# A change to a kernel

A Trainium2 kernel in raw Bass. Each change is traced through the code before it is run; then its result is given, and at the end why.

## The inputs

From the reference program:

~~~python
kernel_name = 'mk_perceiver_d2_seqx_r4_be23e5'
~~~

The reference program's inputs, by name, type and shape:

~~~text
x: float32 [32, 32, 256]
ctx_1024: float32 [32, 257, 256]
L0_xattn_w_q: float32 [256, 256]
L0_xattn_w_k: float32 [256, 256]
L0_xattn_w_v: float32 [256, 256]
L0_xattn_w_o: float32 [256, 256]
L0_xattn_b_o: float32 [256]
L0_attn_norm_w: float32 [256]
L0_attn_W_in: float32 [1024, 256]
L0_attn_conv_w: float32 [512, 1, 4]
L0_attn_conv_b: float32 [512]
L0_attn_W_x: float32 [192, 512]
L0_attn_W_dt: float32 [512, 64]
L0_attn_b_dt: float32 [512]
L0_attn_A_log: float32 [512, 64]
L0_attn_Dp: float32 [512]
L0_attn_W_out: float32 [256, 512]
L0_ffn_g1: float32 [256]
L0_ffn_g2: float32 [256]
L0_ffn_Wq: float32 [256, 256]
L0_ffn_Wkc: float32 [64, 256]
L0_ffn_Wvc: float32 [64, 256]
L0_ffn_Wo: float32 [256, 256]
L0_ffn_Wr: float32 [8, 256]
L0_ffn_expert_bias: float32 [8]
L0_ffn_sW1: float32 [256, 256]
L0_ffn_sW2: float32 [256, 256]
L0_ffn_sW3: float32 [256, 256]
L0_ffn_eW1: float32 [8, 256, 256]
L0_ffn_eW2: float32 [8, 256, 256]
L0_ffn_eW3: float32 [8, 256, 256]
L1_attn_Wq: float32 [256, 256]
L1_attn_Wk: float32 [256, 256]
L1_attn_Wv: float32 [256, 256]
L1_attn_conv_q: float32 [256, 4]
L1_attn_conv_k: float32 [256, 4]
L1_attn_conv_v: float32 [256, 4]
L1_attn_W_init: float32 [1, 16, 16, 16]
L1_attn_ln_gamma: float32 [16]
L1_attn_ln_beta: float32 [16]
L1_attn_Wg: float32 [256, 256]
L1_attn_Wo: float32 [256, 256]
L1_ffn_gate_w: float32 [256, 8]
L1_ffn_gate_b: float32 [8]
L1_ffn_w1: float32 [8, 256, 512]
L1_ffn_b1: float32 [8, 512]
L1_ffn_w2: float32 [8, 512, 256]
L1_ffn_b2: float32 [8, 256]
~~~

## The kernel

This version passes the check below. Parts that the changes do not touch are left out, as marked.

~~~python
from contextlib import ExitStack
import concourse.bass as bass
import numpy as np
from concourse import mybir
ALU = mybir.AluOpType
ACT = mybir.ActivationFunctionType
AX = mybir.AxisListType
F32 = mybir.dt.float32
BF16 = mybir.dt.bfloat16
U32 = mybir.dt.uint32
P = 128
B = 32
# ... lines 13 to 23 left out
DI = 512
IC = DI // P
NS = 64
# ... lines 27 to 38 left out
SHARED = ([(0, f"slot_ctx{j}", f"x_ctx{j}", 16 * (B // 2)) for j in range(2)]
         + [(0, "tile_qblk", "x_qblk", DC * B), (0, "tile_norm", "x_norm", B), (0, "tile_rec", "x_rec", B)]
         + [(0, "once_1", "x_vl", 1), (0, "once_2", "x_vlast", 1)]
         + [(1, "once_3", "m_ea", 1), (1, "once_4", "m_eat", 1), (1, "once_5", "m_eaev", 1)]
# ... lines 43 to 50 left out
         + [(stage, f"both_{n}", name, events) for n, (name, events, later) in enumerate(
             (("m_lus", 124, "d_vT"), ("m_ln", 4, "d_choice"), ("m_alt", 1, "d_bw"), ("m_alev", 1, "d_least")))
# ... lines 53 to 78 left out
    def at(self, name, n):
        return self[name], self.base.get(name, (name, 0))[1] + n
class Chain:
    def __init__(self, eng, sem):
        self.eng, self.sem, self.n = eng, sem, 0
    def link(self, ins):
        self.n += 1
        ins.then_inc(self.sem, 1)
        self.eng.wait_ge(self.sem, self.n)
# ... lines 88 to 92 left out
def build(nc, A, out, first=0, last=5):
    ctx = ExitStack()
    with ctx:
        S = Sems(nc, ctx, first)
        ar = ctx.enter_context(nc.sbuf_tensor("arena", [P, 51 * 1024], F32))
        ps = ctx.enter_context(nc.psum_tensor("ps", [P, 8, HALF], F32))
        dist = nc.dram_tensor("dist", (3, T, 87), F32, kind="Internal").ap()
        def view(off, *shape):
            n = int(np.prod(shape))
            v = ar[:, off:off + n]
            if len(shape) == 1:
                return v
            names = "abcd"[:len(shape)]
            return v.rearrange(f"p ({' '.join(names)}) -> p {' '.join(names)}", **dict(zip(names, shape)))
        def bview(off, *shape):
            n = int(np.prod(shape))
            v = ar[:, off:off + (n + 1) // 2].bitcast(BF16)
            if len(shape) == 1:
                return v
            names = "abcd"[:len(shape)]
            return v.rearrange(f"p ({' '.join(names)}) -> p {' '.join(names)}", **dict(zip(names, shape)))
        K = 1024
        xT = view(0, DC, T)
        CONST = 44 * K
        EXTRA = 46 * K + 64
        ident = view(CONST, P)
# ... lines 119 to 122 left out
        identb = bview(CONST + 428, P)
# ... lines 124 to 148 left out
        def norm_pe(pe, name, src, sq, rms=False):
# ... lines 150 to 163 left out
            for h in range(NH):
                pe.wait_ge(*S.at(f"{name}_rec", h + 1))
                for t in range(4 * h, 4 * h + 4):
                    mm = nc.tensor.transpose(ps[:, 2 + h, (t % 4) * P:(t % 4 + 1) * P],
                                             n_r[:, t:t + 1].broadcast_to([P, P]), ident)
# ... lines 169 to 181 left out
        def norm_dve(ch, name, src, xc, dst, rms=False, gain=None):
            dve = ch.eng
            if not rms:
                for h in range(NH):
                    dve.wait_ge(*S.at(f"{name}_mean", h + 1))
                    sl = slice(h * HALF, (h + 1) * HALF)
                    nc.vector.tensor_tensor(xc[:, :, sl], src[:, :, sl],
                                            ps[:, h:h + 1, :].broadcast_to([P, DC, HALF]),
                                            ALU.subtract).then_inc(S[f"{name}_xc"], 1)
# ... lines 191 to 194 left out
            for h in range(NH):
                dve.wait_ge(*S.at(f"{name}_bc", h + 1))
                sl = slice(h * HALF, (h + 1) * HALF)
# ... lines 198 to 207 left out
        x0 = dict(
            wq=view(20 * K, DC, D), wk=view(20 * K + 512, DC, D), wv=view(21 * K, DC, D), wo=view(21 * K + 512, DC, D),
            bo=view(22 * K, DC),
            slope=bview(22 * K + 16, 4, P), pos=bview(22 * K + 16 + 256, SK + 1),
# ... lines 212 to 226 left out
        def x_load(sp):
            load(sp, "ld_const", (ident, A["c_ident"]), (mean_w, A["c_mean"]), (hmask, A["c_hmask"]),
# ... lines 229 to 243 left out
        def x_pe(pe):
# ... lines 245 to 272 left out
            def scores(b, j):
# ... lines 274 to 277 left out
                for c in range(DC):
                    for k in range(2):
                        g, r = 2 * c + k, slice(64 * k, 64 * k + 64)
                        nc.tensor.matmul(ps[:, g, 0:SK], x0["qb"][j][r, g * P:(g + 1) * P], x0["kT"][j][r, c, :],
                                         start=True, stop=False)
                    for k in range(2):
                        g, r = 2 * c + k, slice(64 * k, 64 * k + 6)
# ... lines 285 to 287 left out
            def tail(b, j):
                pe.wait_ge(*S.at("x_norm", b + 1))
                for t in range(2):
                    for g in range(4):
                        mm = nc.tensor.transpose(ps[:, 4 + t, g * P:(g + 1) * P],
                                                 x0["p"][j][:, g, t * P:(t + 1) * P], ident)
# ... lines 294 to 332 left out
        def x_act(act):
            act.wait_ge(*S.at("ld_const", dma_n["ld_const"]))
            norm_act(act, "xn", Xn, Xo, 0)
            def keys(b, j):
                act.wait_ge(*S.at("x_k", b + 1))
                nc.scalar.copy(x0["kT"][j], ps[:, 4:6, 0:SK]).then_inc(S["x_kev"], 1)
# ... lines 339 to 344 left out
            def turned(b):
                act.wait_ge(*S.at("x_pt", 2 * b + 1))
                act.wait_ge(*S.at("x_or", b + 1))
                nc.scalar.copy(x0["pT"][:, 0, :], ps[:, 4, :]).then_inc(S["x_pt0ev"], 1)
# ... lines 349 to 362 left out
        def x_dve(ch):
# ... lines 364 to 373 left out
            ch.link(nc.vector.tensor_reduce(x0["par"], hmask.rearrange("p (a i) -> p i a", i=2), AX.X, ALU.add))
            nc.vector.tensor_copy(x0["vl"].rearrange("p c b -> p (c b)"), ps[:, 0, 0:DC * B]).then_inc(S["x_vlast"], 1)
            for r in (slice(0, 6), slice(64, 70)):
# ... lines 377 to 414 left out
            values(B - 1, 1)
            maxima(B - 1, 1)
            outs(B - 2)
            sums(B - 1, 1)
            dve.wait_ge(*S.at("x_norm", B))
            for g in range(4):
                nc.vector.tensor_tensor(x0["spread"][:, g], x0["plast"][:, g, :].unsqueeze(2).broadcast_to([P, B, L]),
                                        x0["own"].unsqueeze(1).broadcast_to([P, B, L]), ALU.mult).then_inc(S["x_spread"], 1)
            outs(B - 1)
            dve.wait_ge(*S.at("x_vlast", 1))
            for g in range(4):
                c, h = g // 2, g % 2
                dve.wait_ge(*S.at("x_last", g + 1))
                ch.link(nc.vector.tensor_tensor(
                    half(x0["last"], c, h).rearrange("p (b q) -> p b q", q=L),
                    ps[:, 4 + g, :].rearrange("p (b q) -> p b q", q=L),
                    x0["vl"][:, c, h * (B // NH):(h + 1) * (B // NH)].unsqueeze(2).broadcast_to([P, B // NH, L]), ALU.mult))
                nc.vector.tensor_tensor(half(Xo, c, h), half(Xo, c, h), half(x0["last"], c, h),
                                        ALU.add).then_inc(S["x_whole"], 1)
            for g in range(4):
                m, h = g // 2, g % 2
                dve.wait_ge(*S.at("xw_mm", g + 1))
                ch.link(nc.vector.scalar_tensor_tensor(out=half(xT, m, h), in0=ps[:, g, :], scalar=x0["bo"][:, m:m + 1],
                                                       in1=half(xT, m, h), op0=ALU.add, op1=ALU.add))
        def x_pool(pool):
            pool.wait_ge(*S.at("ld_const", dma_n["ld_const"]))
            pool.wait_ge(*S.at("xq_ev_d", 4))
            def qblk(b, j):
                if not isinstance(b, int) or b >= 2:
                    pool.wait_ge(*S.at("x_s", b - 1))
                for c in range(DC):
                    nc.gpsimd.tensor_tensor(
                        x0["qb"][j][:, c * 256:(c + 1) * 256].rearrange("p (h q) -> p h q", h=HPC),
                        Xq[:, c, bass.ds(b * L, L)].unsqueeze(1).broadcast_to([P, HPC, L]),
                        hmask.unsqueeze(2).broadcast_to([P, HPC, L]), ALU.mult).then_inc(S["x_qblk"], 1)
            def normed(b, j):
                pool.wait_ge(*S.at("x_rec", b + 1))
                nc.gpsimd.tensor_tensor(x0["plast"][:, :, bass.ds(b, 1)], x0["p"][j][:, :, SK - 1:SK],
                                        x0["st"][j][:, 2, :].unsqueeze(2), ALU.mult)
                nc.gpsimd.tensor_tensor(x0["p"][j][:, :, 0:SK - 1], x0["p"][j][:, :, 0:SK - 1],
                                        x0["st"][j][:, 2, :].unsqueeze(2).broadcast_to([P, 4, SK - 1]),
                                        ALU.mult).then_inc(S["x_norm"], 1)
            qblk(0, 0)
            qblk(1, 1)
            normed(0, 0)
            with pool.Fori(0, B // 2 - 1) as i:
                b = 2 * i
                qblk(b + 2, 0)
                normed(b + 1, 1)
                qblk(b + 3, 1)
                normed(b + 2, 0)
            normed(B - 1, 1)
        m_xm = view(6 * K, IC, T)
        m_z = view(10 * K, IC, T)
        m_u = view(14 * K, IC, T)
        m_dt = view(24 * K, T)
        m_delta = view(18 * K, TT, DI)
        m_du = view(22 * K, TT, DI)
        m_e = view(26 * K, TT, DI)
        m_p = view(30 * K, TT, DI)
        m_wx = view(22 * K, IC, 5 * 64)
        m_wdt = view(23 * K + 512, DI)
        m_win = view(42 * K, DC, 2 * DI)
        SM = CONST + 512
        m_wout = view(SM, IC, D)
        m_a = view(SM + 1024, IC, NS)
        m_cw = view(SM + 1280, IC, KW)
        m_cb1, m_dp, m_nw = (view(SM + 1296 + 4 * n, IC) for n in range(3))
        m_diag = view(EXTRA, IC, KW, P)
        SEQS = 2
        PAIRS = B // SEQS
        GROUPS = 4
        GP = PAIRS // GROUPS
        TAIL = EXTRA + 2048
        m_C = view(TAIL, PAIRS * L * SEQS + 32)
        m_EA = view(TAIL + 1056, DI)
# ... lines 491 to 500 stand in the diff
        m_blk = view(2 * K, 2, CH, SEQS, NS)
        m_row = view(34 * K, 2, CH, DI)
        m_h = view(6 * K, 2, 2, 2, DI)
        m_xa = view(26 * K, 2, 2, 2, DI)
        YS = 16
        m_ys = view(30 * K, 2, DI)
        m_yt = view(18 * K, TT, DI)
        m_yg = view(22 * K, IC, T)
        STEPS = GROUPS * L
        SHARE = 256
        def rated(n):
            return n < STEPS and n % L > 0
        m_order = [("r", 1), ("l", 1)]
        for n in range(STEPS):
            m_order += [("d0", n)] + [("r", n + 2)] * rated(n + 2) + [("d1", n)] + [("l", n + 2)] * rated(n + 2)
        m_pos = {x: k for k, x in enumerate(m_order)}
        m_used = {x: k + 1 for k, x in enumerate(x for x in m_order if x[0] != "l")}
        m_turn = {x[1]: k for k, x in enumerate(x for x in m_order if x[0] == "r")}
        m_rows = nc.dram_tensor("m_rows", (2, B, L, DI), F32, kind="Internal").ap()
        m_bd = nc.dram_tensor("m_bd", (B, L, NS), F32, kind="Internal").ap()
        m_yd = nc.dram_tensor("m_yd", (B, L // 16, 16, DI), F32, kind="Internal").ap()
        def strided(v, r):
            return v[r:P:32]
        def m_load(sp):
            sp.wait_ge(*S.at("mn_in", 1))
            load(sp, "ld_m1", (m_nw[:, 0:DC], A["L0_attn_norm_w"]), (m_win, A["L0_attn_W_in"]))
            load(sp, "ld_m0", (m_cw, A["L0_attn_conv_w"]))
            load(sp, "ld_m", (m_cb1, A["L0_attn_conv_b"]), (m_dp, A["L0_attn_Dp"]),
                 (m_a, A["L0_attn_A_log"]), (m_wx, A["L0_attn_W_x"]), (m_wdt[0:64], A["L0_attn_W_dt"]),
                 (m_wout, A["L0_attn_W_out"]))
            with nc.allow_non_contiguous_dma(reason="the bias as one row"):
                load(sp, "ld_mb", (m_wdt[64:65].rearrange("p (c q) -> p c q", c=IC),
                                   A["L0_attn_b_dt"].rearrange("q c -> c q").unsqueeze(0)))
            def keep_b(h):
                sp.wait_ge(*S.at("m_bev", h + 1))
                sp.dma_start(m_bd[16 * h:16 * h + 16].rearrange("(q s) t n -> (s t) q n", s=4),
                             m_Btok[:, 4 * h:4 * h + 4]).then_inc(S[f"m_st{h}"], 16)
            def keep_row(ty, q):
                if ty == 0 and q % 2:
                    sp.wait_ge(*S.at("m_ln", q // 2 + 1))
                else:
                    sp.wait_ge(*S.at(("m_delta", "m_dudone")[ty], q + 1))
                src = m_du if ty else m_p if q % 2 else m_delta
                sp.dma_start(m_rows[ty, 4 * q:4 * q + 4].rearrange("s t d -> (s t) d"),
                             src[:, q, :]).then_inc(S[f"m_st{q // 4}"], 16)
            def chunk(c):
                g, k, buf = c // NCH, c % NCH, c % 2
                if c == 0:
                    sp.wait_ge(*S.at("m_blk0", 2))
                if c >= 2:
                    sp.wait_ge(*S.at("m_fill", m_pos["d1", CH * (c - 2) + CH - 1] + 1))
                for s in range(SEQS):
                    for ty in range(2):
                        src = m_rows[ty, 8 * g:8 * g + 8, CH * k:CH * k + CH].rearrange("(j s) t d -> s j (t d)", s=SEQS)[s]
                        sp.dma_start(strided(m_row[:, buf].rearrange("p t d -> p (t d)"), 2 * ty + s),
                                     src).then_inc(S[f"m_row{buf}"], 16)
                    src = m_bd[8 * g:8 * g + 8, CH * k:CH * k + CH].rearrange("(j s) t n -> s j t n", s=SEQS)[s]
                    dst = strided(m_blk[:, buf, :, s, :], 2 + s)
                    sp.dma_start(dst, src).then_inc(S[f"m_blk{buf + 1}"], 16)
            def y_keep(v):
                sp.wait_ge(*S.at("m_yev", v + 1))
                for j in range(GP):
                    for z in range(SEQS):
                        sp.dma_start(m_yd[8 * (v // 2) + 2 * j + z, v % 2],
                                     m_ys[32 * j + z:32 * j + 32:2, v % 2]).then_inc(S[f"m_yk{v % 2}"], 16)
            def y_back(g):
                for buf in range(2):
                    sp.wait_ge(*S.at(f"m_yk{buf}", 128 * (g + 1)))
                for q in (2 * g, 2 * g + 1):
                    sp.dma_start(m_yt[:, q, :], m_yd[4 * q:4 * q + 4].rearrange("s a t d -> (s a t) d"))\
                        .then_inc(S[f"m_yb{g // 2}"], 16)
            for h in range(NH):
                keep_b(h)
                for q in range(4 * h, 4 * h + 4):
                    keep_row(0, q)
                for q in range(4 * h, 4 * h + 4):
                    keep_row(1, q)
                if h == 0:
                    sp.wait_ge(*S.at("m_st0", 144))
                    sp.wait_ge(*S.at("mr_out", 4))
                    sp.wait_ge(*S.at("m_xused", 1))
                    chunk(0)
                    chunk(1)
            sp.wait_ge(*S.at("m_st1", 144))
            for c in range(2, GROUPS * NCH):
                chunk(c)
                if c % 2 == 0 and c >= 4:
                    y_keep((c - 4) // 2)
                    if c % 4 == 2:
                        y_back((c - 6) // 4)
            y_keep(2 * GROUPS - 2)
            y_keep(2 * GROUPS - 1)
            y_back(GROUPS - 1)
        def ring(n):
            return 2 * (n % 3)
        def bank_of(h, i):
            return 4 * h + (i + 3) % 4
        def m_pe(pe):
            norm_pe(pe, "mn", xT, U[2])
            norm_pe(pe, "mr", U[1], U[2], rms=True)
            pe.wait_ge(*S.at("mr_out", 4))
            pe.wait_ge(*S.at("ld_m1", dma_n["ld_m1"]))
            dense_pe(pe, "mi", [(P, [(m_win[:, k, m * P:(m + 1) * P], half(U[2], k, h)) for k in range(DC)])
                                for h in range(NH) for m in range(IC)], "d" * 8, list(range(8)))
            def product(bank, rows, pairs, done):
                for k, (lhsT, rhs) in enumerate(pairs):
                    mm = nc.tensor.matmul(ps[0:rows, bank, :], lhsT, rhs, start=(k == 0), stop=(k == len(pairs) - 1))
                mm.then_inc(S[done], 1)
            pe.wait_ge(*S.at("m_taps", IC * KW))
            for h in range(NH):
# ... lines 611 to 616 stand in the diff
                        mm = nc.tensor.matmul(y3[:, :, s:], m_diag[:, c, KW - 1 - s, :], x3[:, :, :L - s],
                                              start=(s == 0), stop=(s == KW - 1), skip_group_check=True)
                    mm.then_inc(S["mc_mm"], 1)
# ... lines 620 to 625 stand in the diff
                    for k in range(IC):
                        mm = nc.tensor.matmul(ps[:, IC * h + 2, i * NS:(i + 1) * NS], m_u[:, k, q * P:(q + 1) * P],
                                              m_wx[:, k, 64:128], start=(k == 0), stop=(k == IC - 1))
                mm.then_inc(S["m_bmm"], 1)
                pe.wait_ge(*S.at("m_dtev", h + 1))
                pe.wait_ge(*S.at("ld_mb", 16))
                pe.wait_ge(*S.at("m_zero", 3))
                for i in range(4):
                    q = 4 * h + i
                    if i == 2:
                        pe.wait_ge(*S.at("m_cev", 2 * h + 2))
                    if i == 3:
                        pe.wait_ge(*S.at("m_bev", h + 1))
                    nc.tensor.matmul(ps[:, bank_of(h, i), :], m_dt[0:65, q * P:(q + 1) * P], m_wdt[0:65],
                                     start=True, stop=True).then_inc(S["md_mm"], 1)
            for h in range(NH):
                for i in range(4):
                    q = 4 * h + i
                    pe.wait_ge(*S.at("md_ev", 2 * q + 2))
                    for c in range(IC):
                        mm = nc.tensor.transpose(ps[:, bank_of(h, i), c * P:(c + 1) * P], m_u[:, c, q * P:(q + 1) * P], ident)
                    mm.then_inc(S["mu_mm"], 1)
            for h in range(NH):
                for i in range(4):
                    if h == 0:
                        pe.wait_ge(*S.at("m_dudone", i + 1))
                    else:
# ... lines 653 to 669 stand in the diff
            pe.wait_ge(*S.at("m_selok", 1))
            def room(x):
                k = m_pos[x]
                if k >= 3:
                    gone = m_order[k - 3]
                    if gone[0] == "l":
                        pe.wait_ge(*S.at("m_lus", m_turn[gone[1]] + 1))
                    else:
                        pe.wait_ge(*S.at("m_use", m_used[gone]))
                return ring(k)
            def spread(bank, weights, n, u, start=True):
                for jj in range(2):
                    r = slice(32 * (2 * u + jj), 32 * (2 * u + jj) + 32)
                    mm = nc.tensor.matmul(ps[:, bank + jj, :], weights[r], m_row[r, n // CH % 2, n % CH, :],
                                          start=start, stop=True)
                mm.then_inc(S["m_fill"], 1)
            sel = m_sel.rearrange("p s n -> p (s n)")
            def rates(n):
                arrived(n)
# ... lines 689 to 697 stand in the diff
                spread(room((f"d{u}", n)), m_blk[:, n // CH % 2, n % CH].rearrange("p s n -> p (s n)"), n, u)
            came = set()
            def arrived(n):
                c = n // CH
                if c not in came:
                    came.add(c)
                    pe.wait_ge(*S.at(f"m_row{c % 2}", 64 * (c // 2 + 1)))
                    pe.wait_ge(*S.at(f"m_blk{c % 2 + 1}", 32 * (c // 2 + 1)))
            def read_out(n):
                v, k = n // YS, n % YS
                rows = 2 * (YS - k)
                pe.wait_ge(*S.at("m_use", m_used["d1", n]))
                if k == 0 and v >= 2:
                    pe.wait_ge(*S.at("m_yev", v - 1))
                for u in range(2):
                    for jj in range(2):
                        j = 2 * u + jj
                        o = FRONT + ((GP * (n // L) + j) * L + n % L) * SEQS + 2
                        mm = nc.tensor.matmul(ps[32 * j:32 * j + rows, 6 + v % 2, :], m_C[:, o - rows:o],
                                              m_h[:, u, n % 2, jj, :], start=True, stop=True)
                mm.then_inc(S["m_y"], 1)
            rates(1)
            logs(1)
            for n in range(STEPS):
                drive(n, 0)
                if n:
                    read_out(n - 1)
                if rated(n + 2):
                    rates(n + 2)
                drive(n, 1)
                if rated(n + 2):
                    logs(n + 2)
            read_out(STEPS - 1)
            pe.wait_ge(*S.at("m_use", len(m_used)))
            pe.wait_ge(*S.at("m_yev", 2 * GROUPS))
            for h in range(NH):
                pe.wait_ge(*S.at(f"m_yb{h}", 64))
                for c in range(IC):
                    for i in range(4):
                        mm = nc.tensor.matmul(ps[:, 4 * h + c, i * P:(i + 1) * P], m_yt[:, 4 * h + i, c * P:(c + 1) * P],
                                              m_back.rearrange("p a b -> p (a b)"), start=True, stop=True)
                    mm.then_inc(S["m_yT"], 1)
            for h in range(NH):
                pe.wait_ge(*S.at("m_gate", 2 * h + 2))
                for m in range(DC):
                    product(2 * h + m, P, [(m_wout[:, k, m * P:(m + 1) * P], half(m_yg, k, h)) for k in range(IC)],
                            "mo_mm")
        def m_act(act):
            act.wait_ge(*S.at("ld_m0", dma_n["ld_m0"]))
            for c in range(IC):
                for j in range(KW):
                    nc.scalar.activation(m_diag[:, c, j, :], ident, ACT.Copy,
                                         scale=m_cw[:, c, j:j + 1]).then_inc(S["m_taps"], 1)
            norm_act(act, "mn", U[1], U[2], 0)
            act.wait_ge(*S.at("mn_out", 2))
            norm_act(act, "mr", U[1], U[2], 1, rms=True)
            act.wait_ge(*S.at("ld_m", dma_n["ld_m"]))
            nc.scalar.activation(m_a2, m_a.unsqueeze(2).broadcast_to([P, IC, SEQS, NS]), ACT.Exp).then_inc(S["m_ea"], 1)
            act.wait_ge(*S.at("m_zero", 3))
            for h in range(NH):
                for c in range(IC):
                    g = IC * h + c
                    act.wait_ge(*S.at("mc_mm", g + 1))
                    nc.scalar.activation(half(m_u, c, h), ps[:, g, :], ACT.Silu,
# ... lines 762 to 767 stand in the diff
                    r = slice(NS * s, NS * s + NS)
                    nc.scalar.copy(m_C[r, FRONT + h * per * L * SEQS:FRONT + (h + 1) * per * L * SEQS]
# ... lines 770 to 775 stand in the diff
                    q = 4 * h + i
                    act.wait_ge(*S.at("md_mm", q + 1))
                    nc.scalar.activation(m_delta[:, q, :], ps[:, bank_of(h, i), :], ACT.Relu).then_inc(S["md_ev"], 1)
                    nc.scalar.activation(m_e[:, q, :], ps[:, bank_of(h, i), :], ACT.Abs).then_inc(S["md_ev"], 1)
                act.wait_ge(*S.at("md_ev", 8 * h + 8))
                nc.scalar.activation(m_e[:, 4 * h:4 * h + 4], m_e[:, 4 * h:4 * h + 4], ACT.Exp, scale=-1.0).then_inc(S["m_e"], 1)
            def logged(h):
                for q in (4 * h + 1, 4 * h + 3):
                    act.wait_ge(*S.at("m_delta", q + 1))
                    nc.scalar.activation(m_p[:, q, :], m_delta[:, q, :], ACT.Ln, bias=m_tiny[:, 0:1]).then_inc(S["m_ln"], 1)
            logged(0)
            for h in range(NH):
# ... lines 788 to 797 stand in the diff
                nc.scalar.activation(m_xa[:, 0, n % 2], m_xa[:, 0, n % 2], ACT.Exp, scale=-1.0).then_inc(S["m_dec"], 1)
            def decay_log(n):
                act.wait_ge(*S.at("m_fill", m_pos["l", n] + 1))
                if n >= 2:
                    act.wait_ge(*S.at("m_use", m_used["d1", n - 2]))
                bank = ring(m_pos["l", n])
                nc.scalar.activation(m_xa[:, 1, n % 2], ps[:, bank:bank + 2, :], ACT.Exp).then_inc(S["m_lus"], 1)
                act.wait_ge(*S.at("m_lus", m_turn[n] + 1))
                nc.scalar.activation(m_xa[:, 1, n % 2], m_xa[:, 1, n % 2], ACT.Exp, scale=-1.0).then_inc(S["m_dec"], 1)
            def keep(v):
                act.wait_ge(*S.at("m_y", YS * v + YS))
                if v >= 2:
                    act.wait_ge(*S.at(f"m_yk{v % 2}", 128 * (v // 2)))
                nc.scalar.copy(m_ys[:, v % 2], ps[:, 6 + v % 2, :]).then_inc(S["m_yev"], 1)
            decay(1)
            decay_log(1)
            for n in range(STEPS):
                if rated(n + 2):
                    decay(n + 2)
                    decay_log(n + 2)
                if n % YS == 1 and n > YS:
                    keep(n // YS - 1)
            keep(2 * GROUPS - 1)
        LOG1P = (1.0, -0.49999982118, 0.33332559466, -0.24987269938, 0.19890744985, -0.16105680168,
                 0.12418411672, -0.08244141191, 0.04147793353, -0.01340739243, 0.00203021383)
        def m_dve(ch):
            dve = ch.eng
            norm_dve(ch, "mn", xT, U[1], U[1])
            signal("mr_in")
            dve.wait_ge(*S.at("ld_m1", dma_n["ld_m1"]))
            norm_dve(ch, "mr", None, U[1], U[2], rms=True, gain=m_nw)
            signal("m_xused")
            for g in range(8):
                dve.wait_ge(*S.at("mi_mm", g + 1))
                nc.vector.tensor_copy(half(m_xm, g % IC, g // IC), ps[:, g, :]).then_inc(S["mi_ev_d"], 1)
            two = view(CONST + 1856, SEQS)
            ch.link(nc.vector.tensor_reduce(two, ident.rearrange("p (j r) -> p r j", r=32)[:, 0:SEQS, :], AX.X, ALU.add))
            for z in range(SEQS):
# ... lines 836 to 841 stand in the diff
                ch.link(nc.vector.tensor_scalar(p, e, LOG1P[-1], None, ALU.mult))
                for k in range(len(LOG1P) - 2, 0, -1):
                    ch.link(nc.vector.scalar_tensor_tensor(out=p, in0=p, scalar=LOG1P[k], in1=e,
                                                           op0=ALU.add, op1=ALU.mult))
                nc.vector.scalar_tensor_tensor(out=p, in0=p, scalar=LOG1P[0], in1=e,
                                               op0=ALU.add, op1=ALU.mult).then_inc(S["m_log"], 1)
                for q in range(4 * h, 4 * h + 4):
                    dve.wait_ge(*S.at("m_delta", q + 1))
                    dve.wait_ge(*S.at("mu_mm", q + 1))
                    nc.vector.tensor_tensor(m_du[:, q, :], m_delta[:, q, :], ps[:, bank_of(h, q % 4), :],
                                            ALU.mult).then_inc(S["m_dudone"], 1)
            def flat(v):
                return v.rearrange("p j d -> p (j d)")
            def rate(n):
                bank = ring(m_pos["r", n])
                dve.wait_ge(*S.at("m_fill", m_pos["r", n] + 1))
                if n >= 2:
                    dve.wait_ge(*S.at("m_use", m_used["d0", n - 2]))
                nc.vector.tensor_tensor(m_xa[:, 0, n % 2], m_EA.unsqueeze(1).broadcast_to([P, 2, DI]),
                                        ps[:, bank:bank + 2, :], ALU.mult).then_inc(S["m_use"], 1)
            def carry(n):
                own = slice(2 * DI - SHARE, 2 * DI)
                dve.wait_ge(*S.at("m_dec", 2 * m_turn[n] + 1))
                dve.wait_ge(*S.at("m_use", m_used["d0", n - 1]))
                x = flat(m_xa[:, 0, n % 2])[:, own]
                ch.link(nc.vector.tensor_tensor(x, x, flat(m_h[:, 0, (n - 1) % 2])[:, own], ALU.mult))
            def state(n, u):
                x = f"d{u}", n
                bank = ring(m_pos[x])
                dve.wait_ge(*S.at("m_fill", m_pos[x] + 1))
                if n >= 2:
                    dve.wait_ge(*S.at("m_y", n - 1))
                if n % L == 0:
                    nc.vector.tensor_copy(m_h[:, u, n % 2], ps[:, bank:bank + 2, :]).then_inc(S["m_use"], 1)
                    return
                dve.wait_ge(*S.at("m_kept", 2 * m_turn[n] + u + 1))
                nc.vector.tensor_tensor(m_h[:, u, n % 2], m_xa[:, u, n % 2], ps[:, bank:bank + 2, :],
                                        ALU.add).then_inc(S["m_use"], 1)
            dve.wait_ge(*S.at("m_eaev", 1))
            rate(1)
            for n in range(STEPS):
                if SHARE and n % L:
                    carry(n)
                state(n, 0)
                if rated(n + 2):
                    rate(n + 2)
                state(n, 1)
            for h in range(NH):
                for c in range(IC):
                    dve.wait_ge(*S.at("m_yT", IC * h + c + 1))
                    nc.vector.scalar_tensor_tensor(out=half(m_yg, c, h), in0=half(m_u, c, h),
                                                   scalar=m_dp[:, c:c + 1], in1=ps[:, 4 * h + c, :],
                                                   op0=ALU.mult, op1=ALU.add).then_inc(S["my_ev"], 1)
            dve.wait_ge(*S.at("m_res", 1))
            for g in range(4):
                m, h = g % 2, g // 2
                dve.wait_ge(*S.at("mo_mm", g + 1))
                ch.link(nc.vector.tensor_tensor(half(xT, m, h), half(xT, m, h), ps[:, g, :], ALU.add))
        def m_pool(pool):
            nc.gpsimd.memset(m_tiny, 1e-37).then_inc(S["m_zero"], 1)
            nc.gpsimd.memset(m_C, 0.0).then_inc(S["m_zero"], 1)
            nc.gpsimd.memset(m_dt, 1.0).then_inc(S["m_zero"], 1)
            pool.wait_ge(*S.at("mn_out", 2))
            nc.gpsimd.tensor_tensor(xT, xT, U[1], ALU.add).then_inc(S["m_res"], 1)
            nc.gpsimd.memset(m_row.rearrange("p b t d -> p (b t d)"), 0.0).then_inc(S["m_blk0"], 1)
            pool.wait_ge(*S.at("mr_out", 4))
            pool.wait_ge(*S.at("m_res", 1))
            nc.gpsimd.memset(m_blk.rearrange("p b t s n -> p (b t s n)"), 0.0).then_inc(S["m_blk0"], 1)
            for h in range(NH):
                pool.wait_ge(*S.at("m_log", h + 1))
                pool.wait_ge(*S.at("md_ev", 8 * h + 8))
                for q in range(4 * h, 4 * h + 4):
                    nc.gpsimd.tensor_tensor(m_delta[:, q, :], m_delta[:, q, :], m_p[:, q, :],
                                            ALU.add).then_inc(S["m_delta"], 1)
            def carry(n, u):
                own = slice(0, 2 * DI if u else 2 * DI - SHARE)
                pool.wait_ge(*S.at("m_dec", 2 * m_turn[n] + u + 1))
# ... lines 919 to 933 left out
        def router_areas(o):
            return dict(w=view(o, DC, E), b=view(o + 16, E), lg=view(o + 24, TT, E), pr=view(o + 88, TT, E),
                        m8=view(o + 152, TT, E), ix=view(o + 216, TT, E).bitcast(U32), ixf=view(o + 280, TT, E),
                        e1=view(o + 344, TT, E), e2=view(o + 408, TT, E), s=view(o + 472, 4, TT),
                        cT=view(o + 512, T), cS=view(o + 512 + T, T), split=bview(o + 512 + 2 * T, TT, 3, E),
                        rows=bview(o + 608 + 2 * T, T), pick=bview(o + 1120 + 2 * T, E))
# ... lines 940 to 957 left out
        def route_dve(ch, n, R, renorm):
            dve, ln = ch.eng, ch.link
# ... lines 960 to 966 left out
            v.tensor_tensor(R["lg"], R["lg"], over_e(R["s"][:, 0, :]), ALU.subtract).then_inc(S[n + "_sub"], 1)
# ... lines 968 to 978 left out
            if renorm:
                v.tensor_tensor(R["s"][:, 1, :], R["m8"][:, :, 1], R["m8"][:, :, 0], ALU.subtract).then_inc(S[n + "_d"], 1)
# ... lines 981 to 984 left out
        def route_weights(ch, n, R, renorm):
            ln, v = ch.link, nc.vector
# ... lines 987 to 995 left out
            for k in range(2):
                ln(v.tensor_copy(R["split"][:, :, k], rest))
                ln(v.tensor_tensor(R["e2"], rest, R["split"][:, :, k], ALU.subtract))
                rest = R["e2"]
            v.tensor_copy(R["split"][:, :, 2], rest).then_inc(S[n + "_cm"], 1)
        def route_pick(ch, R):
            ch.link(nc.vector.tensor_reduce(R["s"][:, 0, 0:E], ident[:, 0:3 * E].rearrange("p (k e) -> p e k", e=E),
                                            AX.X, ALU.add))
            ch.link(nc.vector.tensor_copy(R["pick"], R["s"][:, 0, 0:E]))
# ... lines 1005 to 1051 left out
        def f_pe(pe):
# ... lines 1053 to 1067 left out
            def sc(t):
# ... lines 1069 to 1072 left out
                for hd in range(4):
                    r = slice(64 * (hd % 2), 64 * (hd % 2) + 64)
# ... lines 1075 to 1078 left out
            def turn(t):
                pe.wait_ge(*S.at("f_norm", t + 1))
                for hd in range(4):
                    mm = nc.tensor.transpose(ps[:, 4 + t % 2, hd * P:(hd + 1) * P], f_S[t % 2][:, hd, :], ident)
# ... lines 1083 to 1104 left out
            def up(v, h, j, e):
                for f in range(2):
                    for part in range(2):
                        if not isinstance(v, int) or v or f:
                            pe.wait_ge(*S.at(("fe_sa", "fe_sb")[part], 2 * v + f))
                        for k in range(DC):
                            mm = nc.tensor.matmul(ps[:, 4 + part, :],
                                                  f_w13[j][:, k, part * D + f * P:part * D + (f + 1) * P],
# ... lines 1113 to 1143 left out
        def f_act(act):
# ... lines 1145 to 1147 left out
            for n in range(2):
                act.wait_ge(*S.at("f_v", n + 1))
                nc.scalar.copy(f_v[:, 4 * n:4 * n + 4, :].rearrange("p a b -> p (a b)"), ps[:, 6 + n, :])\
                    .then_inc(S["f_vev"], 1)
            for t in range(TT + 1):
# ... lines 1153 to 1158 left out
                if t >= 1:
# ... lines 1160 to 1162 left out
                    nc.scalar.copy(f_pT[(t - 1) % 2], ps[:, 4 + (t - 1) % 2, :]).then_inc(S["f_ptev"], 1)
# ... lines 1164 to 1176 left out
        def f_dve(ch):
# ... lines 1178 to 1187 left out
            def soft(t):
# ... lines 1189 to 1196 left out
                ch.link(nc.vector.tensor_reduce(st[:, 2, :], f_S[t % 2], AX.X, ALU.max))
# ... lines 1198 to 1207 left out
            for g in range(4):
                m, h = g // 2, g % 2
                dve.wait_ge(*S.at("fw_mm", g + 1))
                ch.link(nc.vector.tensor_tensor(half(U[1], m, h), half(U[1], m, h),
# ... lines 1212 to 1216 left out
            def product(v, r, h, f, e):
# ... lines 1218 to 1223 left out
                if e:
                    dve.wait_ge(*S.at("fe_c", v - 1))
                    ins = nc.vector.tensor_tensor(f_h[h][:, f, :], f_sb, ps[:, 6 + h, :], ALU.mult)
# ... lines 1227 to 1242 left out
            for g in range(4):
                ch.link(nc.vector.tensor_tensor(half(xT, g // 2, g % 2), half(xT, g // 2, g % 2),
                                                ps[:, g, :], ALU.add))
        def heads_out(dve, t):
            dve.wait_ge(*S.at("f_pv", t + 1))
            for o in range(2):
                r = slice(64 * o, 64 * o + 64)
# ... lines 1250 to 1268 left out
        d_ctx = [view(28 * K + 2056 * g if g < TT - 1 else EXTRA, DC, SL * SK) for g in range(TT)]
# ... lines 1270 to 1275 left out
        d_F = bview(5376, 3, 2 + SLOTS * WW)
        d_V = bview(9816, SLOTS, WW)
        d_least = view(12776, SLOTS, WW)
        d_D = view(EXTRA + 2056, SLOTS, WW)
# ... lines 1280 to 1288 left out
        def lane(k):
            return slice(B * k, B * k + B)
        def d_load(sp):
# ... lines 1292 to 1294 left out
            def back(g):
                sp.wait_ge(*S.at(f"d_out{g % 2}", 16 * (g // 2) + 16))
                for k in range(SEG):
                    r = slice(B * k + SL * g, B * k + SL * g + SL)
# ... lines 1299 to 1306 left out
            for g in range(TT):
                for r in (slice(0, 80), slice(80, W)):
                    sp.dma_start(d_ct[g][r], A["ctx_rows"][r, g * SL:g * SL + SL]).then_inc(S[f"d_rows{g // 4}"], 16)
        held = view(CONST, 2 * P).bitcast(BF16)
        def d_pe(pe):
            norm_pe(pe, "dn", xT, U[2])
            def tile(g):
# ... lines 1314 to 1319 left out
                for k in range(DC):
                    for bi in range(SL):
                        own = slice(bi * SK, (bi + 1) * SK)
# ... lines 1323 to 1325 left out
                for k in range(DC):
                    for bi in range(SL):
                        own = slice(bi * SK, (bi + 1) * SK)
# ... lines 1329 to 1354 left out
            def turn(g):
# ... lines 1356 to 1358 left out
                for c in range(DC):
                    mm = nc.tensor.transpose(ps[:, 6 + g % 2, c * P:(c + 1) * P], d_tm[g % 2][:, c * P:(c + 1) * P], ident)
# ... lines 1361 to 1379 left out
        def d_act(act):
# ... lines 1381 to 1411 left out
            for s in range(SLOTS):
                act.wait_ge(*S.at("d_fwd", max(3 * s, 1)))
                nc.scalar.copy(d_least[lane(1), s, 0:1], d_R[lane(0), s, W:WW]).then_inc(S["d_least"], 1)
            def turned(first, n):
                lo, (e, _) = SLOTS - first - n, turned_to(first)
                act.wait_ge(*S.at("d_vT", first + n))
                nc.scalar.copy(d_M[0:W, lo:lo + n].rearrange("p s b -> p (s b)"),
                               ps[0:W, e % 4, :].bitcast(BF16)[:, 0:n * PB])\
                    .then_inc(S["d_mev"], 1)
            for n in range(SLOTS - 1):
                act.wait_ge(*S.at("d_v", n + 1))
                for k in range(SEG - 1):
                    nc.scalar.copy(d_E[lane(k), 0:1], d_V[lane(k + 1), SLOTS - 1 - n, W:WW]).then_inc(S["d_choice"], 1)
# ... lines 1425 to 1427 left out
            for g in range(TT):
# ... lines 1429 to 1431 left out
                nc.scalar.copy(d_tm[g % 2], ps[:, 4 + g % 2, 0:D]).then_inc(S["d_tm"], 1)
# ... lines 1433 to 1436 left out
        def d_dve(ch):
# ... lines 1438 to 1446 left out
            ch.link(nc.vector.tensor_copy(d_bb, ps[:, 4, 0:TT]))
# ... lines 1448 to 1471 left out
            ch.link(nc.vector.memset(d_R[lane(0), 0, 1:2], 0.0))
# ... lines 1473 to 1482 left out
            own = slice(1, WW)
            ch.step(nc.vector.tensor_tensor(dg[:, :, W:0:-1], R[:, 0:SLOTS, 0:W], R[:, 0:SLOTS, own], ALU.is_le))
            ch.link(nc.vector.tensor_tensor(least[:, :, own], R[:, 1:SLOTS + 1, 0:W], least[:, :, own], ALU.subtract))
            ch.link(nc.vector.scalar_tensor_tensor(out=up[:, :, own], in0=dg[:, :, own], scalar=-TINY,
# ... lines 1487 to 1490 left out
            ch.link(nc.vector.tensor_tensor(dg[:, :, own], dg[:, :, own], up[:, :, own], ALU.is_gt))
# ... lines 1492 to 1544 left out
        def t_pe(pe):
# ... lines 1546 to 1560 left out
            for t in range(TT):
                for c in range(DC):
                    o = (t % 2) * D + c * P
                    mm = nc.tensor.transpose(ps[:, 4 + (t // 2 + 1) % 4, o:o + P], t_x[2][:, c, t * P:(t + 1) * P], ident)
# ... lines 1565 to 1567 left out
            for g in range(8):
# ... lines 1569 to 1571 left out
                for t in range(4 * h, 4 * h + 4):
                    mm = nc.tensor.transpose(ps[:, g % 4, (t % 4) * P:(t % 4 + 1) * P],
                                             t_rep[:, n, t, c * P:(c + 1) * P], ident)
# ... lines 1575 to 1601 left out
            def turn(h):
                pe.wait_ge(*S.at("t_ln", h + 1))
                for t in range(TT // NH * h, TT // NH * (h + 1)):
                    for c in range(DC):
                        mm = nc.tensor.transpose(ps[:, 2 * c + h, (t % 4) * P:(t % 4 + 1) * P],
                                                 t_o[:, t, c * P:(c + 1) * P], ident)
# ... lines 1608 to 1620 left out
        def t_act(act):
            norm_act(act, "tn", U[1], U[2], 0)
            for g in range(16):
# ... lines 1624 to 1626 left out
                nc.scalar.copy(half(dst, m, h), ps[:, g % 8, :]).then_inc(S["tp_ev_a"], 1)
# ... lines 1628 to 1640 left out
            for n in range(4):
                act.wait_ge(*S.at("t_vT", n + 1))
                nc.scalar.copy(t_v[:, 2 * n:2 * n + 2, :].rearrange("p a b -> p (a b)"), ps[:, 4 + (n + 1) % 4, :])\
                    .then_inc(S["t_vev"], 1)
            def evict(t):
                act.wait_ge(*S.at("t_om", t + 1))
                nc.scalar.copy(t_o[:, t, :], ps[:, 4 + t % 2, 0:D]).then_inc(S["t_oev"], 1)
            def squares(h):
                act.wait_ge(*S.at("t_cen", h + 1))
                own = slice(TT // NH * h, TT // NH * (h + 1))
# ... lines 1651 to 1663 left out
        def t_dve(ch):
            dve, ln = ch.eng, ch.link
# ... lines 1666 to 1668 left out
            for n in range(6):
# ... lines 1670 to 1675 left out
                for s in range(1, KW):
                    ins = v.scalar_tensor_tensor(out=y3[:, :, s:], in0=x3[:, :, :L - s],
# ... lines 1678 to 1704 left out
            def centre(h):
# ... lines 1706 to 1709 left out
                v.tensor_tensor(o4, o4, wide(stat(1, h)), ALU.subtract).then_inc(S["t_cen"], 1)
# ... lines 1711 to 1770 left out
        def g_pe(pe):
# ... lines 1772 to 1797 left out
            for t in range(TT):
                mm = nc.tensor.transpose(ps[0:E, t // 4, (t % 4) * P:(t % 4 + 1) * P], f_R["e1"][:, t, :], ident)
# ... lines 1800 to 1823 left out
        def g_act(act):
# ... lines 1825 to 1844 left out
            nc.scalar.copy(f_R["cT"][0:E, :], ps[0:E, 0:2, :].rearrange("p a b -> p (a b)")).then_inc(S["gr_gev"], 1)
# ... lines 1846 to 1850 left out
        def g_dve(ch):
# ... lines 1852 to 1876 left out
            for g in range(4):
                ch.link(nc.vector.tensor_tensor(half(xT, g // 2, g % 2), half(xT, g // 2, g % 2),
# ... lines 1879 to 1897 left out
        def _(dve):
            ch = Chain(dve, S["dve_own"])
            dve.wait_ge(*S.at("ld_const", dma_n["ld_const"]))
            ch.link(nc.vector.tensor_copy(identb, ident))
# ... lines 1902 to 1954 left out
def layout(inputs):
# ... lines 1956 to 1973 left out
    a[pre + "A_log"] = np.ascontiguousarray(np.asarray(inputs[pre + "A_log"]).reshape(IC, P, NS).transpose(1, 0, 2))
# ... lines 1975 to 2021 left out
~~~

## The check

Each version is built for the chip and then run in the instruction-level simulator with its race detector on. The run must end, and the outputs must be finite and agree with the reference within bounds. A version can fail by a data race, a semaphore race, a deadlock, NaN or inf, wrong values, a read of memory that it has not written, or a refusal by the build. The simulator fills memory that was never written with NaN and refuses most reads of bytes that still belong to an earlier tile. The race detector takes semaphore waits and drains, with what follows from them, as order. Queue order serves between TensorE's matmuls and transposes, except in the row-tile case below; on another engine it does not order a compute instruction's write after an earlier compute instruction's read, whatever the distance. It also counts as data races, when nothing orders them, two engines on one PSUM bank and 32-partition quadrant, reads included; two matmuls from different row tiles of one tiling mode into one bank and quadrant; and two Pool instructions in which different Q7 cores both read or both write the same 16 partitions, the cores being counted from each operand's start partition. A wait on an engine's compute instruction covers its earlier compute instructions. Most reads of SBUF or PSUM bytes last written under another tensor's name are refused, padding included.

## Change 1, to the kernel above

~~~diff
--- before.py
+++ after.py
@@ -491,10 +491,11 @@
         m_sel = view(TAIL + 1568, SEQS, NS)
         m_a2 = view(TAIL + 1696, IC, SEQS, NS)
         m_Btok = view(TAIL + 2208, TT, NS)
-        m_id2 = view(TAIL + 2720, SEQS, NS)
+        m_id2 = bview(TAIL + 2720, SEQS, NS)
         m_tiny = view(TAIL + 2848, 1)
         m_back = view(TAIL + 2849, P // 16, 16)
-        m_al = view(EXTRA, DI)
+        m_al = [bview(TAIL + 1696, DI), bview(TAIL + 1952, DI), bview(SM + 1024, DI)]
+        m_left = view(TAIL + 2208, DI)
         FRONT = 30
         CH = 8
         NCH = L // CH
@@ -611,6 +612,10 @@
                 for c in range(IC):
                     g = IC * h + c
                     pe.wait_ge(*S.at("mi_ev_d", g + 1))
+                    if g == 6:
+                        pe.wait_ge(*S.at("m_eaev", 1))
+                    if g == 7:
+                        pe.wait_ge(*S.at("m_alev", 1))
                     x3 = half(m_xm, c, h).rearrange("p (b t) -> p b t", t=L)
                     y3 = ps[:, g, :].rearrange("p (b t) -> p b t", t=L)
                     for s in range(KW):
@@ -620,6 +625,17 @@
                 pe.wait_ge(*S.at("ld_m", dma_n["ld_m"]))
                 pe.wait_ge(*S.at("mc_ev_a", IC * h + IC))
                 product(IC * h, 64, [(m_wx[:, k, 0:64], half(m_u, k, h)) for k in range(IC)], "m_dtmm")
+                if h == 0:
+                    pe.wait_ge(*S.at("m_ea", 1))
+                    pe.wait_ge(*S.at("mi_ev_d", 8))
+                    for c in range(IC):
+                        mm = nc.tensor.transpose(ps[:, 6, c * P:(c + 1) * P], m_a2[:, c].rearrange("p s n -> p (s n)"), ident)
+                    mm.then_inc(S["m_eat"], 1)
+                    for c in range(IC):
+                        for jj in range(2):
+                            mm = nc.tensor.matmul(ps[NS * jj:NS * jj + NS, 7, c * P:(c + 1) * P], m_a[:, c, :], ident,
+                                                  start=True, stop=True)
+                    mm.then_inc(S["m_alt"], 1)
                 product(IC * h + 1, P, [(m_wx[:, k, 192:320], half(m_u, k, h)) for k in range(IC)], "m_cmm")
                 for i in range(4):
                     q = 4 * h + i
@@ -653,17 +669,7 @@
                         pe.wait_ge(*S.at("mz_ev", i + 1))
                     product(bank_of(0, i), P, [(m_win[:, k, (IC + i) * P:(IC + i + 1) * P], half(U[2], k, h))
                                                for k in range(DC)], "mz_mm")
-            pe.wait_ge(*S.at("m_ea", 1))
-            pe.wait_ge(*S.at("mz_ev", 5))
-            for c in range(IC):
-                mm = nc.tensor.transpose(ps[:, 3, c * P:(c + 1) * P], m_a2[:, c].rearrange("p s n -> p (s n)"), ident)
-            mm.then_inc(S["m_eat"], 1)
             pe.wait_ge(*S.at("mz_ev", 8))
-            for c in range(IC):
-                for jj in range(2):
-                    mm = nc.tensor.matmul(ps[NS * jj:NS * jj + NS, 2, c * P:(c + 1) * P], m_a[:, c, :], ident,
-                                          start=True, stop=True)
-            mm.then_inc(S["m_alt"], 1)
             pe.wait_ge(*S.at("m_dudone", TT))
             pe.wait_ge(*S.at("m_eaev", 1))
             pe.wait_ge(*S.at("m_alev", 1))
@@ -689,9 +695,11 @@
                 spread(room(("r", n)), sel, n, 0)
             def logs(n):
                 bank = room(("l", n))
-                for jj in range(2):
-                    r = slice(NS * jj, NS * jj + NS)
-                    nc.tensor.matmul(ps[:, bank + jj, :], m_id2[r].rearrange("p s n -> p (s n)"), m_al[r], start=True, stop=False)
+                for part in range(3):
+                    for jj in range(2):
+                        r = slice(NS * jj, NS * jj + NS)
+                        nc.tensor.matmul(ps[:, bank + jj, :], m_id2[r].rearrange("p s n -> p (s n)"), m_al[part][r],
+                                         start=(part == 0), stop=False)
                 spread(bank, sel, n, 1, start=False)
             def drive(n, u):
                 arrived(n)
@@ -762,6 +770,9 @@
                                          bias=m_cb1[:, c:c + 1]).then_inc(S["mc_ev_a"], 1)
                 act.wait_ge(*S.at("m_dtmm", h + 1))
                 nc.scalar.copy(m_dt[0:64, h * HALF:(h + 1) * HALF], ps[0:64, IC * h, :]).then_inc(S["m_dtev"], 1)
+                if h == 0:
+                    act.wait_ge(*S.at("m_eat", 1))
+                    nc.scalar.copy(m_EA, ps[:, 6, :]).then_inc(S["m_eaev"], 1)
                 act.wait_ge(*S.at("m_cmm", h + 1))
                 per = PAIRS // NH
                 for s in range(SEQS):
@@ -770,6 +781,7 @@
                                    .rearrange("p (j t s) -> p j t s", t=L, s=SEQS)[:, :, :, s],
                                    ps[r, IC * h + 1, :].rearrange("p (j s t) -> p j s t", s=SEQS, t=L)[:, :, s, :]).then_inc(S["m_cev"], 1)
                 act.wait_ge(*S.at("m_bmm", h + 1))
+                act.wait_ge(*S.at("m_alev", 1))
                 nc.scalar.copy(m_Btok[:, 4 * h:4 * h + 4].rearrange("p q n -> p (q n)"),
                                ps[:, IC * h + 2, 0:4 * NS]).then_inc(S["m_bev"], 1)
                 for i in range(4):
@@ -788,10 +800,6 @@
                 for i in range(4):
                     act.wait_ge(*S.at("mz_mm", 4 * h + i + 1))
                     nc.scalar.activation(half(m_z, i, h), ps[:, bank_of(0, i), :], ACT.Silu).then_inc(S["mz_ev"], 1)
-            act.wait_ge(*S.at("m_eat", 1))
-            nc.scalar.copy(m_EA, ps[:, 3, :]).then_inc(S["m_eaev"], 1)
-            act.wait_ge(*S.at("m_alt", 1))
-            nc.scalar.copy(m_al, ps[:, 2, :]).then_inc(S["m_alev"], 1)
             logged(1)
             def decay(n):
                 act.wait_ge(*S.at("m_use", m_used["r", n]))
@@ -836,6 +844,12 @@
                 ch.step(nc.vector.tensor_tensor(m_id2[:, z], ident[:, 0:NS], ident[:, NS:P], ALU.add))
             ch.link(nc.vector.tensor_copy(m_back, ident.rearrange("p (a b) -> p a b", b=16)[:, :, ::-1]))
             nc.vector.tensor_copy(m_sel, two.unsqueeze(2).broadcast_to([P, SEQS, NS])).then_inc(S["m_selok"], 1)
+            dve.wait_ge(*S.at("m_alt", 1))
+            ch.link(nc.vector.tensor_copy(m_al[0], ps[:, 7, :]))
+            ch.link(nc.vector.tensor_tensor(m_left, ps[:, 7, :], m_al[0], ALU.subtract))
+            ch.link(nc.vector.tensor_copy(m_al[1], m_left))
+            ch.link(nc.vector.tensor_tensor(m_left, m_left, m_al[1], ALU.subtract))
+            nc.vector.tensor_copy(m_al[2], m_left).then_inc(S["m_alev"], 1)
             for h in range(NH):
                 e, p = (v[:, 4 * h:4 * h + 4] for v in (m_e, m_p))
                 dve.wait_ge(*S.at("m_e", h + 1))
~~~

### Trace

1. Hunks in order:
 - Views: `m_id2` becomes bf16. `m_al` becomes three bf16 views, at TAIL+1696, TAIL+1952 and SM+1024. `m_left` is new, at TAIL+2208.
 - PE conv: g 6 waits `m_eaev`, g 7 waits `m_alev`.
 - PE, h = 0: the `m_a2` transposes move to bank 6 and the `m_a` matmuls to bank 7. The old blocks (banks 3 and 2, wait `mz_ev` 5) go.
 - `logs`: six bf16 matmuls replace two fp32 ones.
 - ACT: the `m_EA` copy moves into h = 0, `m_Btok` waits `m_alev`, the old copies go.
 - DVE: a five-instruction split writes `m_al` and increments `m_alev`.

2. Addresses, in fp32 words. `m_a2` is IC·SEQS·NS = 4·2·64 = 512 words, TAIL+1696 to TAIL+2208. A bf16 view of 512 elements takes 256 words, so `m_al[0]` is 1696–1952 and `m_al[1]` 1952–2208: exactly `m_a2`. `m_al[2]` is SM+1024 to SM+1280: exactly `m_a` (4·64 = 256), ending where `m_cw` starts. `m_left` is 2208–2720: exactly `m_Btok` (8·64 = 512). `m_id2` needs 64 of its 128 words. Three overlays therefore need ordering. All lie in the one tensor `arena`, so no other tensor's name is involved.

3. Does DVE overwrite `m_a2` or `m_a` while still read? `m_a2` is read only by the four transposes and `m_a` by the ACT `Exp` and the eight `m_alt` matmuls. DVE begins with `dve.wait_ge(*S.at("m_alt", 1))`. That increment rides on the last matmul, after the transposes on the same queue, and PE matmuls complete in program order. PE also waited `m_ea` 1 first, which covers the `Exp`. So `m_alt` stands behind every reader; the overlay is ordered.

4. `m_left` against `m_Btok`: ACT writes `m_Btok` for h = 0 only after `act.wait_ge(*S.at("m_alev", 1))`. `m_alev` sits on `nc.vector.tensor_copy(m_al[2], m_left)`, the last reader of `m_left`. SP reads `m_Btok` only after `m_bev`. For h = 1 the wait has long been met. Ordered.

5. The split itself. `ch.link` waits on each instruction before the next, so the reads of `m_al[0]`, `m_left` and `m_al[1]` and the in-place rewrite of `m_left` are ordered after the earlier accesses. Each `tensor_tensor` has at most one PSUM input (`ps[:, 7, :]`, fp32). Outputs are in SBUF, so the narrow PSUM write warning does not apply. No reduction has bf16 output: `two` stays fp32, and `m_id2` is an elementwise add giving only 0 and 1.

6. Bank 6 and 7 on entry. `mi` fills banks 0–7 and DVE evicts all eight, g into bank g. PE waits `mi_ev_d` 8 before writing 6 and 7. At h = 0 the conv has used banks 0–3, `m_dtmm` bank 0, then `m_cmm` bank 1 and `m_bmm` bank 2. `bank_of(0, i)` is 3, 0, 1, 2. Nothing else at h = 0 touches 6 or 7.

7. Bank 6 and 7 on exit. ACT reads bank 6 after `m_eat` and increments `m_eaev`; DVE reads bank 7 twice, the second read linked before `m_alev`. Conv g = 6 (h = 1, c = 2) waits `m_eaev`, g = 7 waits `m_alev`. Earlier h = 1 work is in banks 4 and 5. PE writes bank 7 while ACT may read bank 6: different banks, no collision.

8. Are all bytes of bank 7 written? For c = 0..3 and jj = 0, 1 the outputs cover partitions 0–63 and 64–127, columns 128c to 128c+127. Each `start=True` clears bits of its bank and quadrants, and per the Trainium skill's PSUM page only bits, not data, so earlier columns survive, and no later matmul accumulates there. The two halves are column tiles with K = 128, not row tiles. The tile is complete.

9. Deadlock? PE at h = 0 needs `mc_ev_a` 4 (ACT `Silu`, after `m_ea`), then `m_ea` 1 and `mi_ev_d` 8. DVE reaches `mi_ev_d` 8 from `mi_mm` alone, then makes `m_id2`, `m_back`, `m_sel`, and waits `m_alt`. ACT copies `m_dt`, then waits `m_eat`; PE supplies it with no further ACT need. PE goes on to `m_cmm`, `m_bmm`. ACT waits `m_bmm` 1, then `m_alev` 1; DVE gives that from `m_alt`. PE at i = 2 waits `m_cev` 2 and at i = 3 `m_bev` 1, both now reachable. DVE next waits `m_e` 1, which comes after `md_mm` 4. No cycle. For h = 1, conv waits are already reachable.

10. Removed waits. `mz_ev` 5 guarded bank 3 reuse, no longer reused there. `mz_ev` 8 stays before the scan, as do `m_dudone` TT, `m_eaev` 1, `m_alev` 1 and `m_selok` 1. Thus rates' banks 0–5 and `read_out`'s banks 6–7 are free: `m_dudone` 8 follows reads of h = 1's banks 7, 4, 5, 6. ACT no longer waits `m_alt`.

11. Semaphore counts: `m_ea`, `m_eat`, `m_eaev`, `m_alt`, `m_alev` each still get one increment, as the table says. `m_alev` shares a semaphore with `d_least`, and its incrementer is now DVE, while `d_least` is ACT. Could a `d_least` increment meet a wait for `m_alev` ? ACT passes its own `m_alev` wait in h = 0, and PE's conv and pre-scan waits lie before results stage d depends on. The stage base handling is left out; nothing printed opens a race.

12. `logs`, n = 1: `room(("l",1))` has position 1, bank 2. Part 0 starts banks 2 (rows 0–63) and 3 (rows 64–127); parts 1 and 2 add from the same row halves into the same banks; `spread` adds `sel` rows 64–95 to bank 2 and 96–127 to bank 3, stop and `m_fill`. One start per bank, accumulation proper. Row tiles meeting in a bank are of 64-row then 32-row size, as different modes; the three parts add no new tile pair. A middle step, n = 33 excluded or 40, uses the same pattern at another ring slot; the last n = 127 uses the same pattern. Both operands of each of the six `m_id2` by `m_al` matmuls are bf16, PSUM is fp32.

13. Values: `m_id2` 0/1 is exact in bf16. Each bf16 part takes 8 significant bits and the remainder is formed in fp32, so three parts carry about 24 bits of `A_log`. `m_EA` is the same transpose as before, from bank 6. The result stays at fp32 accuracy.

14. `m_EA` at TAIL+1056 to 1568 is written earlier than before. It lies past `m_diag` (ends at TAIL) and `m_C` (1056 words), and before `m_sel`. The old `m_al` at EXTRA overlapped `m_diag`; the new places do not. Whether an omitted line prefetches into the new `m_al` bytes during the scan is not visible.

15. Weighing: no fault found. The riskiest access is `m_left` over `m_Btok`, closed by the ACT wait on `m_alev`; next is bank 7, closed by the g = 7 wait. Forecast: it should pass, the residue being omitted lines on buffer reuse.

Verdict before the run: it passes the check (chance of passing: 88 in 100).

### Result

The version passed the check. It also gave the right result on a Trainium2 chip.

## Why change 1 passed

A near version failed with a data race:

~~~text
PsumBankConflict: PSUM bank conflict (core 0): PE WRITE(ps) and the earlier Activation READ(ps) both use PSUM bank 0, partitions 0-31, and nothing orders them: the earlier instruction is Activation instruction #264 and engine PE is only synchronized with Activation instructions through #262.
Prior Instruction I-4173 : ACT Activation wait:S[mz_mm]>=6 out=[dt.float32@arena_set+11776:[[52224, 128], [1, 512]]] in=[dt.float32@ps_set:[[4096, 128], [1, 512]], 0, 1, 0] func=ActivationFunctionType.Silu  update:S[mz_ev]++1
[cut]
~~~

From that version to this one:

~~~diff
--- before.py
+++ after.py
@@ -670,4 +670,5 @@
                     product(bank_of(0, i), P, [(m_win[:, k, (IC + i) * P:(IC + i + 1) * P], half(U[2], k, h))
                                                for k in range(DC)], "mz_mm")
+            pe.wait_ge(*S.at("mz_ev", 8))
             pe.wait_ge(*S.at("m_dudone", TT))
             pe.wait_ge(*S.at("m_eaev", 1))
~~~

The easiest place to break is the first scan write after the `mz` products. `bank_of(0, i)` gives banks 3, 0, 1, 2 in both halves, and ACT reads them for `m_z`. PE's loop waits only `mz_ev` 1 to 4, in its second half, so the last four Silu reads stay open. `rates(1)` then writes banks 0 and 1, since `m_pos` of `("r", 1)` is 0.

In the parent, `m_eaev` and `m_alev` came from ACT copies after all eight Silu reads, so those waits also covered them. Change 1 moves the first into h = 0 and gives the second to DVE. The surviving `pe.wait_ge(*S.at("mz_ev", 8))` now closes the gap; `m_dudone` is a DVE count that follows only earlier ACT work.

The near version lacks that line. Its message names ACT #264, waiting `mz_mm` 6, reading bank 0: the output offset 11776 is `half(m_z, 1, 1)`. PE was synchronized through #262, the fourth Silu. The PE write is not identified; the `rates(1)` matmul is likely. The deciding rule, from the PSUM page and the check, is that two engines may not touch one bank and quadrant unordered.

The trace in hindsight. The forecast was right. Step 10 decided it: "`mz_ev` 8 stays before the scan", so banks 0–3 are free; `m_dudone` covers banks 4 and 5. It did not say that the moved `m_eaev` and `m_alev` no longer imply the Silu reads.

Step 12 is false at "n = 33 excluded": `rated` needs `n % L > 0` and L is 32, so 32 is excluded and 33 runs.

Steps 11 and 14 left doubts on left-out lines (the stage base, a prefetch into the new `m_al` bytes). The pass settles both for the checker, and the chip run gave the right result.

To carry over. When a removed or moved block carried a semaphore that other waits relied on, list which earlier reads each surviving wait still covers, and check the next writer of every PSUM bank against that list.
